# A change to a kernel

A Trainium2 kernel in Tile. Each change is traced through the code before it is run; then its result is given, and at the end why.

## The inputs

From the reference program:

~~~python
kernel_name = 'mk_gnn_preln_d1_gnn_r8_1a4c0d'
_drawn_inputs = setup_inputs
def setup_inputs(seed: int=0):
    np.random.seed(seed)
    _w = jnp.asarray
    def _rec_inputs():
        import jax
        import jax.numpy as jnp
        _gk = jax.random.key(seed)
        x = -0.0005121 + 1.001 * jax.random.normal(jax.random.fold_in(_gk, 1), (6250, 64), jnp.float32)
        _s = jax.random.randint(jax.random.fold_in(_gk, 2), (100000,), 0, 6250, jnp.int32)
        _d = jax.random.randint(jax.random.fold_in(_gk, 3), (100000,), 0, 6250, jnp.int32)
        _loop = jnp.arange(6250, dtype=jnp.int32)
        src = jnp.concatenate([_s, _d, _loop])
        dst = jnp.concatenate([_d, _s, _loop])
        _o = jnp.argsort(dst, stable=True)
        src = src[_o]
        dst = dst[_o]
        edge_attr_64 = -8.16379e-05 + 0.999858 * jax.random.normal(jax.random.fold_in(_gk, 12), (206250, 64), jnp.float32)
        return (x, src, dst, edge_attr_64)
    x, src, dst, edge_attr_64 = _rec_inputs()
    def _L0_gnn_setup():
        import jax, jax.numpy as jnp
        import numpy as np
        N_NODES = 6250
        N_EDGES = 200000
        HID = 64
        key = jax.random.key(seed)
        ks = jax.random.split(key, 8)
        node_feat = jax.random.normal(ks[0], (N_NODES, HID), dtype=jnp.float32)
        edge_feat = jax.random.normal(ks[1], (N_EDGES, HID), dtype=jnp.float32)
        src = jax.random.randint(ks[2], (N_EDGES,), 0, N_NODES, dtype=jnp.int32)
        dst = jax.random.randint(ks[3], (N_EDGES,), 0, N_NODES, dtype=jnp.int32)
        s1 = 1.0 / np.sqrt(HID)
        s2 = 1.0 / np.sqrt(2 * HID)
        W1 = jax.random.uniform(ks[4], (HID, 2 * HID), jnp.float32, -s1, s1)
        b1 = jax.random.uniform(ks[5], (2 * HID,), jnp.float32, -s1, s1)
        W2 = jax.random.uniform(ks[6], (2 * HID, HID), jnp.float32, -s2, s2)
        b2 = jax.random.uniform(ks[7], (HID,), jnp.float32, -s2, s2)
        return {'node_feat': node_feat, 'edge_feat': edge_feat, 'src': src, 'dst': dst, 'W1': W1, 'b1': b1, 'W2': W2, 'b2': b2}
    _L0_gnn_all = _L0_gnn_setup()
    _L0_gnn_in = {k: v for k, v in _L0_gnn_all.items() if k in ('W1', 'b1', 'W2', 'b2')}
    del _L0_gnn_all
    return {'x': x, 'src': src, 'dst': dst, 'edge_attr_64': edge_attr_64, 'L0_gnn_W1': _L0_gnn_in['W1'], 'L0_gnn_b1': _L0_gnn_in['b1'], 'L0_gnn_W2': _L0_gnn_in['W2'], 'L0_gnn_b2': _L0_gnn_in['b2']}
def setup_inputs(seed=0):
    import zlib
    import numpy as np
    out = dict(_drawn_inputs(seed))
    spreads = {}
    factors = {'L0_gnn_b1': 7.07, 'L0_gnn_b2': 3.761}
    for name, (base, spread) in spreads.items():
        noise = np.random.default_rng([zlib.crc32(name.encode()), seed]).standard_normal(out[name].shape)
        drawn = base * np.exp(spread * noise) if base else spread * noise
        out[name] = jnp.asarray(drawn.astype(out[name].dtype))
    for name, factor in factors.items():
        out[name] = (out[name] * factor).astype(out[name].dtype)
    return out
~~~

## The kernel

This version passes the check below. Parts that the changes do not touch are left out, as marked.

~~~python
from contextlib import ExitStack
import concourse.bass as bass
import concourse.tile as tile
from concourse import mybir
from concourse.bass import ds
from concourse.masks import make_identity
from concourse._compat import with_exitstack
F32 = mybir.dt.float32
BF16 = mybir.dt.bfloat16
I32 = mybir.dt.int32
I16 = mybir.dt.int16
AF = mybir.ActivationFunctionType
OP = mybir.AluOpType
AX = mybir.AxisListType
PSUM = bass.MemoryType.PSUM
P = 128
N = 6250
E = 206250
D = 64
# ... lines 20 to 22 left out
J = 8
G = -(-E // (P * J))
GN = 256
GB = 2
W = 42
CN = 42
JQ = 4
JP = 3
CT = JQ * JP
CE = CT * P
CQ = JP * P
QS = (0, 8, 19, 21)
WQ = 21
QP = 32
assert WQ <= QP and JQ * QP == 128 and QS[-1] + WQ == CN
# ... lines 38 to 44 stand in the diff
LO_BITS = 7
# ... lines 46 to 60 stand in the diff
FAR = 16383
ST = 6
STEPS = BT // ST
# ... lines 64 to 70 stand in the diff
NR = GN * P * J // L1 // P
# ... lines 72 to 87 stand in the diff
    dram = ctx.enter_context(tc.tile_pool(name="dram", bufs=1, space=bass.MemoryType.DRAM))
    ps = ctx.enter_context(tc.tile_pool(name="ps", bufs=2, space=PSUM))
    work = ctx.enter_context(tc.tile_pool(name="work", bufs=2))
    small = ctx.enter_context(tc.tile_pool(name="small", bufs=1))
    table = dram.tile([HI * P, D], F32, name="table")
    packed = dram.tile([QA * 2 * P * J, 1], I32, name="packed")
# ... lines 94 to 100 stand in the diff
    order = tc.manual_schedule()
    order.__enter__()
    firsts_i = small.tile([P, NR], I32, name="firsts_i")
    nc.sync.dma_start(firsts_i.unsqueeze(2), dst_g.rearrange("q h (r k) -> q (h r) k", k=L1)[:, :, 0:1])
    src = pr.tile([P, GA * J], I32, name="src")
    nc.scalar.dma_start(src, src_t[:, :GA * J])
    dstn = pr.tile([P, 2, P * J], I32, name="dstn")
    nc.sync.dma_start(dstn, dst_g)
    firstp_i = small.tile([1, GP], I32, name="firstp_i")
    nc.scalar.dma_start(firstp_i.rearrange("o (q h k) -> o q h k", h=2, k=1),
                        dst_g[GA // 2:G // 2, :, 0:1].unsqueeze(0))
    xl = consts.tile([P, HI + 1, D], F32, tag="x", name="xl")
    nc.sync.dma_start(xl[:, :HI - 1, :], x[:N - N % P, :].rearrange("(h l) d -> l h d", l=P))
    nc.gpsimd.memset(xl[:, HI - 1, :], 0.0)
    nc.sync.dma_start(xl[:N % P, HI - 1, :], x[N - N % P:, :])
# ... lines 116 to 132 left out
    nc.gpsimd.iota(iota_hw, pattern=[[HW, IC + 1]], base=0, channel_multiplier=0,
                   allow_small_or_imprecise_dtypes=True)
    iota_v = pr.tile([P, P], F32, name="iota_v")
    nc.gpsimd.iota(iota_v, pattern=[[V, P]], base=-HW, channel_multiplier=0,
                   allow_small_or_imprecise_dtypes=True)
    nfirst = small.tile([P, IC], F32, name="nfirst")
    nc.gpsimd.iota(nfirst, pattern=[[HW, IC]], base=0, channel_multiplier=V,
                   allow_small_or_imprecise_dtypes=True)
    ident = consts.tile([P, P], F32, name="ident")
    make_identity(nc, ident)
    iota = consts.tile([P, WR], F32, name="iota")
    nc.gpsimd.iota(iota, pattern=[[1, WR]], base=0, channel_multiplier=0,
                   allow_small_or_imprecise_dtypes=True)
    iota_lo = consts.tile([P, P], BF16, name="iota_lo")
    nc.gpsimd.iota(iota_lo, pattern=[[1, P]], base=0, channel_multiplier=0,
                   allow_small_or_imprecise_dtypes=True)
# ... lines 149 to 153 left out
    for k, of in enumerate((1.0 - W, 0.5, WQ - 0.5, SPAN - 0.5)):
        nc.gpsimd.memset(edge_w[:, k:k + 1], of)
    needed = small.tile([1, GP], F32, name="needed")
    nc.gpsimd.iota(needed, pattern=[[31, GP]], base=NEED_P, channel_multiplier=0,
                   allow_small_or_imprecise_dtypes=True)
    begins_i = pr.tile([P, NC], I32, name="begins_i")
    nc.gpsimd.iota(begins_i, pattern=[[CV, NC]], base=P, channel_multiplier=-1)
    row_e = small.tile([1, JQ], F32, name="row_e")
    nc.gpsimd.iota(row_e, pattern=[[CQ, JQ]], base=0, channel_multiplier=0, allow_small_or_imprecise_dtypes=True)
# ... lines 163 to 167 left out
    nc.gpsimd.iota(iota_q, pattern=[[CN, CQ]], base=CN - 1, channel_multiplier=0)
    select = consts.tile([P, W], F32, name="select")
    nc.gpsimd.memset(select, 1.0)
    for q in range(JQ):
        part = select[q * QP:(q + 1) * QP, :]
        nc.gpsimd.affine_select(part, part, pattern=[[1, W]], compare_op=OP.is_equal, fill=0.0, base=-QS[q],
                                channel_multiplier=-1)
        nc.gpsimd.affine_select(part, part, pattern=[[0, W]], compare_op=OP.is_ge, fill=0.0, base=WQ - 1,
                                channel_multiplier=-1)
# ... lines 177 to 193 left out
    nc.vector.tensor_tensor(less, rest.unsqueeze(2).to_broadcast([P, NR, P]),
                            iota_v.unsqueeze(1).to_broadcast([P, NR, P]), op=OP.is_lt)
    pf = ps.tile([P, IC], F32, tag="po", name="pf", bufs=1)
# ... lines 197 to 200 left out
    nc.vector.tensor_scalar(row, pf, float(P * NR - 1), 0.0, op0=OP.add, op1=OP.max)
    row_i = small.tile([P, IC], I32, name="row_i")
    nc.vector.tensor_copy(row_i, row)
    middle = small.tile([P, IC], F32, name="middle")
    nc.vector.tensor_scalar(middle, row, float(L1), float(L1 // 2), op0=OP.mult, op1=OP.add)
    nhalf = small.tile([P, IC], F32, name="nhalf")
    nc.vector.tensor_scalar(nhalf, nfirst, -1.0, 0.5, op0=OP.mult, op1=OP.add)
    def gather(rows, source, index, op=OP.bypass):
        nc.gpsimd.indirect_dma_start(out=rows, out_offset=None, in_=source,
                                     in_offset=bass.IndirectOffsetOnAxis(ap=index, axis=0), compute_op=op)
    first = small.tile([P, IC, 3], F32, name="first")
    first_i = small.tile([P, IC], I32, name="first_i")
    rows_of = {}
    def fetch_row(i):
        rows_of[i] = small.tile([P, L1], I32, name="rows", bufs=6)
        gather(rows_of[i], dst_g.rearrange("q h (r k) -> (q h r) k", k=L1), row_i[:, i:i + 1])
    def seek(i0, n):
        for i in range(i0, i0 + n):
            inrow = small.tile([P, L1], BF16, name="inrow", bufs=2)
            nc.scalar.activation(inrow, rows_of[i], AF.Sign, bias=nhalf[:, i:i + 1], accum_out=first[:, i, 1:2])
    def place(i0, n):
        to = first[:, i0:i0 + n, 0]
        nc.vector.scalar_tensor_tensor(to, first[:, i0:i0 + n, 1], -0.5, middle[:, i0:i0 + n],
                                       op0=OP.mult, op1=OP.add)
        nc.vector.tensor_scalar(first_i[:, i0:i0 + n], to, float(EA), None, op0=OP.min)
    rel = consts.tile([P, NT * RC, JQ, JP], BF16, name="rel")
    dst_p = consts.tile([P, GP, J], I32, name="dst_p")
    rel_p = dst_p.bitcast(F32)
    base_i = consts.tile([1, G], I32, name="base_i")
    row2 = small.tile([P, G], F32, name="row2")
    begins = small.tile([P, NC], F32, name="begins")
    starts_i = small.tile([1, NC], I32, name="starts_i")
    cols = small.tile([P, NT + 1], F32, name="cols")
    cols_i = small.tile([P, NT], I32, name="cols_i")
    known = {}
    def chunk_starts(c0, c1, tag="po", bufs=1):
        px = ps.tile([P, GN], F32, tag=tag, name="pstart", bufs=bufs)
        for i in range(IC):
            a, z = max(-(-i * P // CV), c0), min(-(-(i + 1) * P // CV), c1)
            if a < z:
                nc.tensor.matmul(px[:1, a - c0:z - c0], first[:, i, 0:1], begins[:, a:z], start=True, stop=True)
        known["s", c0] = px
    def chunk_rows(c0, c1):
        px = known.pop(("s", c0))
        s = starts[:, c0:c1]
        nc.vector.tensor_scalar(s, px[:1, :c1 - c0], float(G * P * J - CE), None, op0=OP.min)
        nc.vector.tensor_copy(starts_i[:, c0:c1], s)
    def chunk_columns(t0, t1, tag="po", bufs=1):
        px = ps.tile([P, NT + 1], F32, tag=tag, name="pcols", bufs=bufs)
        n = (t1 - t0) * RC
        assert n <= JP * RC
        quarters = late.tile([P, JP * RC, JQ], F32, tag="dstq", bufs=2, name="quarters")[0:1, :n]
        nc.vector.tensor_tensor(quarters, starts[:, t0 * RC:t1 * RC].unsqueeze(2).to_broadcast([1, n, JQ]),
                                row_e.unsqueeze(1).to_broadcast([1, n, JQ]), op=OP.add)
        rows = [(t, quarters[:, (t - t0) * RC:(t - t0 + 1) * RC, :]) for t in range(t0, t1)]
        if t0 == 0:
            rows.append((NT, row_n))
        for t, of in rows:
            nc.tensor.matmul(px[:, t:t + 1], of.rearrange("o c q -> o (c q)"), ones[0:1, 0:1], start=True, stop=True)
        known["t", t0] = px
    def chunk_index(t0, t1):
        px = known.pop(("t", t0))
        nc.vector.tensor_copy(cols_i[:, t0:t1], px[:, t0:t1])
        nc.vector.tensor_scalar(cols[:, t0:t1], px[:, t0:t1], -float(CN), float(CN * EA), op0=OP.mult, op1=OP.add)
        if t0 == 0:
            nc.vector.tensor_copy(cols[:, NT:], px[:, NT:])
    pvs = {}
    dsts = {}
    def fetch_dst(t):
        dsts[t] = late.tile([P, CQ], I32, tag="dstq", bufs=2, name="dstq")
        gather(dsts[t], dst_g.rearrange("q h (k o) -> (q h k) o", o=1), cols_i[:, t:t + 1])
    def chunk_nodes(t):
        dst = dsts.pop(t)
        relq = dst.bitcast(F32)
        nc.vector.tensor_scalar(relq, dst, cols[:, NT:], float(CN * RC * t), op0=OP.subtract, op1=OP.subtract)
        nc.vector.scalar_tensor_tensor(relq, iota_q, cols[:, t:t + 1], relq, op0=OP.subtract, op1=OP.max)
        known["n", t] = relq
    def chunk_turn(t):
        relq = known.pop(("n", t)).rearrange("r (p k) -> r k p", k=JP)
        pt = ps.tile([P, JP, P], F32, tag="po", name="pdst", bufs=1)
        for k in range(JP):
            nc.tensor.transpose(pt[:, k, :], relq[:, k, :], ident)
        nc.scalar.activation(rel[:, t * RC:(t + 1) * RC].rearrange("p c q k -> p (c q) k"),
                             pt.rearrange("p k r -> p r k"), AF.Copy)
# ... lines 285 to 289 left out
    for b in range(NW):
        c0, c1 = (start[b] // CN, min(start[b + 1], NS) // CN)
        units += [(b, c, min(c1 - c, GB)) for c in range(c0, c1, GB)]
    assert sum(n for _, _, n in units) == NC
    def load(u):
        if u >= len(units):
            return
        _, c, n = units[u]
        at = nc.values_load_multi_w_load_instructions(
            starts_i[0:1, c:c + n], engines=[mybir.EngineType.SP], min_val=0, max_val=G * P * J - CE,
            skip_runtime_bounds_check_because="sums of edges before, at most that by a min")[1]
        feats[u] = [work.tile([P, CT, D], F32, name="feat", bufs=4) for _ in range(n)]
        for k in range(n):
            nc.sync.dma_start(feats[u][k].rearrange("p (q k) d -> p q (k d)", q=JQ),
                              edge[ds(at[k], CE), :].rearrange("(q p k) d -> p q (k d)", p=P, k=JP))
    hot_of = {}
# ... lines 306 to 312 stand in the diff
                                iota[:, :WQ].unsqueeze(1).to_broadcast([P, n * CT, WQ]), op=OP.is_equal)
    def chunk_sum(u):
        n = units[u][2]
        hot, feat = hot_of.pop(u), feats.pop(u)
        for i in range(n):
            for k in range(JP):
                for q in range(JQ):
                    j = q * JP + k
                    nc.tensor.matmul(bank[q * QP:q * QP + WQ, i * D:(i + 1) * D], hot[:, i, j, :], feat[i][:, j, :],
                                     start=(k == 0), stop=(k == JP - 1))
        by_node[u] = work.tile([P, GB, D], F32, name="by_node")
        nc.scalar.activation(by_node[u][:, :n].rearrange("p c d -> p (c d)"), bank[:, :n * D], AF.Copy)
        load(u + 2)
    def chunk_place(u):
        b, c, n = units[u]
        o = (NX * V if b == SB else 0) - start[b]
        of = by_node.pop(u)
        for i in range(n):
            a = (c + i) * CN + o
            nc.tensor.matmul(pvs[b][0][i * D:(i + 1) * D, a:a + CN], of[:, i, :], select, start=False, stop=False)
    to_add = []
    done_at = [0] * G
    def add_sums():
        for g, pa in to_add:
            for b in range(GB):
                done_at[g + b] = max(made)
                to = agg[:, ds(bases.pop(g + b), W)]
                nc.vector.tensor_tensor(to, to, pa[:, b, :], op=OP.add)
# ... lines 341 to 356 stand in the diff
        got = nc.values_load_multi_w_load_instructions(
            base_i[0:1, g:g + n], engines=[mybir.EngineType.DVE], min_val=0, max_val=N - 1,
            skip_runtime_bounds_check_because="clamped to 0 .. N - 1 where base_i is written")[1]
        bases.update({g + i: got[i] for i in range(n)})
    xh = xl[:, :HI, :]
    stat = late.tile([P, 4, HI], F32, name="stat")
    mean, var, rs, t = (stat[:, k, :] for k in range(4))
    thirds = [(0, 16), (16, 32), (32, HI)]
    squares = {}
    def wide(a, h0, h1):
        return a[:, h0:h1].unsqueeze(2).to_broadcast([P, h1 - h0, D])
    def norm_mean():
        nc.vector.tensor_reduce(mean, xh, AX.X, OP.add)
        nc.vector.tensor_scalar(mean, mean, 1.0 / D, None, op0=OP.mult)
# ... lines 371 to 382 stand in the diff
    def norm_scale():
        nc.vector.reciprocal(rs, t)
        nc.vector.tensor_tensor(t, rs, rs, op=OP.mult)
        nc.vector.tensor_tensor(t, t, var, op=OP.mult)
        nc.vector.tensor_scalar(t, t, -0.5, 1.5, op0=OP.mult, op1=OP.add)
        nc.vector.tensor_tensor(rs, rs, t, op=OP.mult)
# ... lines 389 to 395 stand in the diff
        nc.vector.tensor_tensor(xh[:, h0:h1], xh[:, h0:h1], h3[:, h0:h1, :D], op=OP.subtract)
        nc.scalar.activation(h3[:, h0:h1, D:2 * D], xh[:, h0:h1], AF.Copy)
    def norm_c(k):
        h0, h1 = thirds[k]
        nc.vector.tensor_tensor(h3[:, h0:h1, 2 * D:], xh[:, h0:h1], h3[:, h0:h1, D:2 * D], op=OP.subtract)
    for i in range(6):
        fetch_row(i)
# ... lines 403 to 405 left out
    for h in range(2):
        pt = ps.tile([P, J, P], F32, tag="pc", name="psrc")
        for j in range(J):
            nc.tensor.transpose(pt[:GA // 2, j, :], srcv[:, :, h, j], ident)
        nc.scalar.activation(srcl[:GA // 2, h].rearrange("q p j -> q j p"), pt[:GA // 2], AF.Copy)
    firstp = small.tile([1, GP], F32, name="firstp")
    nc.vector.tensor_copy(firstp, firstp_i)
    pe = ps.tile([P, GP], F32, tag="po", name="pe", bufs=1)
# ... lines 414 to 416 left out
    nc.vector.tensor_scalar(begins, begins_i, 0, None, op0=OP.is_equal)
# ... lines 418 to 422 left out
    seek(0, 6)
    norm_mean()
    place(0, 3)
    for i in range(6, 11):
        fetch_row(i)
    for k in range(3):
        norm_center(k)
        seek(6 + k, 1)
    place(3, 3)
    for k in range(3):
# ... lines 433 to 439 stand in the diff
    nc.sync.dma_start(w1s[:D, :], w1)
    nc.sync.dma_start(w1s[D:, :], w1)
    w2s = consts.tile([HID, D], F32, name="w2s")
    nc.sync.dma_start(w2s, w2)
    b1s = consts.tile([HID, 1], F32, name="b1s")
    nc.sync.dma_start(b1s, b1.rearrange("(p o) -> p o", o=1))
    b2s = consts.tile([NP, D], F32, name="b2s")
    nc.sync.dma_start(b2s, b2.partition_broadcast(NP))
# ... lines 448 to 453 stand in the diff
    behind = small.tile([P, IC], F32, name="behind")
    words_of = {}
    def fetch_words(i0, n, p, index):
        words_of[i0] = late.tile([P, 2, SLOTS + 1], I32, name="words", bufs=2)
        for i in range(n):
            gather(words_of[i0][:p, i, :], packed[:, :], index[i])
    def fetch_pair(i0):
        n = min(2, IC - i0)
        fetch_words(i0, n, P, [first_i[:, i:i + 1] for i in range(i0, i0 + n)])
    unpacked = {}
    def unpack(i0, n, p, base):
        words = words_of.pop(i0)
        klo = late.tile([P, 2, SLOTS], I32, name="klo")
        khi = late.tile([P, 2, SLOTS + 1], I32, name="khi")
        nc.vector.tensor_scalar(klo[:p, :n], words[:p, :n, :SLOTS], P - 1, None, op0=OP.bitwise_and)
        nc.vector.tensor_scalar(khi[:p, :n], words[:p, :n], LO_BITS, None, op0=OP.logical_shift_right)
        klof = klo.bitcast(F32)
        nc.scalar.activation(klof[:p, :n], klo[:p, :n], AF.Copy)
        khif = late.tile([P, 2, SLOTS + 1], F32, name="khif")
        nc.vector.tensor_tensor(khif[:p, :n], khi[:p, :n], base.unsqueeze(2).to_broadcast([p, n, SLOTS + 1]),
                                op=OP.subtract)
        unpacked[i0] = klof, khif
    def turn(i0, n, p, cols):
        klof, khif = unpacked.pop(i0)
        pk = ps.tile([P, 2, 2, P], F32, tag="po", name="pk", bufs=1)
        for i in range(n):
            nc.tensor.transpose(pk[:, 0, i, :p], klof[:p, i, :], ident[:p, :p])
            nc.tensor.transpose(pk[:, 1, i, :p], khif[:p, i, :SLOTS], ident[:p, :p])
        pk = pk.rearrange("s k i p -> s k (i p)")
        for a, z, col in cols:
            nc.scalar.activation(keys[:, :, col:col + z - a, :],
                                 pk[:, :, a:z].unsqueeze(3).to_broadcast([P, 2, z - a, 2]), AF.Copy)
        if i0 < IC:
            nc.scalar.activation(behind[:, i0:i0 + n], khif[:, :n, SLOTS], AF.Copy)
    def unpack_pair(i0):
        n = min(2, IC - i0)
        unpack(i0, n, P, nbase[:, i0:i0 + n])
    def turn_pair(i0):
        n = min(2, IC - i0)
        end = min(n * P, NWIN - i0 * P)
        mid = min(max(SB * BT - i0 * P, 0), end)
        turn(i0, n, P, [(a, z, i0 * P + a + o) for a, z, o in ((0, mid, 0), (mid, end, NX)) if a < z])
    second_n = consts.tile([1, NX], I32, name="second_n")
    second_b = small.tile([NX, 1], F32, name="second_b")
    def second_flags():
        fl = small.tile([P, 3, IC], F32, name="fl")
        rank, tmp, one = (fl[:, k, :] for k in range(3))
        flag = small.tile([P, IC], BF16, name="flag")
        nc.vector.tensor_scalar(tmp, behind, 0.0, None, op0=OP.is_ge)
        nc.vector.scalar_tensor_tensor(flag, behind, float(SPAN), tmp, op0=OP.is_lt, op1=OP.mult)
        nc.vector.tensor_scalar(first[:, :, 2], first[:, :, 0], float(SLOTS), float(EA), op0=OP.add, op1=OP.min)
        nc.vector.tensor_scalar(first[:, :, 1], nbase, float(SPAN), None, op0=OP.add)
        nc.vector.tensor_scalar(one, nfirst, float(DUMP), None, op0=OP.subtract)
        prk = ps.tile([P, IC], F32, tag="po", name="prk", bufs=1)
        nc.tensor.matmul(prk, below, flag, start=True, stop=False)
        for i in range(IC - 1):
            nc.tensor.matmul(prk[:, i + 1:], onesb, flag[:, i:i + 1].to_broadcast([P, IC - 1 - i]),
                             start=False, stop=(i == IC - 2))
# ... lines 512 to 518 stand in the diff
        px, pn = pxn[:, :2], pxn[:, 2:]
        for i in range(IC):
            nc.tensor.matmul(px[:NX, :], pick[:, i, :], first[:, i, 1:3], start=(i == 0), stop=(i == IC - 1))
        for i in range(IC):
            nc.tensor.matmul(pn[:1, :], one[:, i:i + 1], pick[:, i, :], start=(i == 0), stop=(i == IC - 1))
        return lambda: second_words(px, pn)
    def second_words(px, pn):
        second_i = small.tile([NX, 1], I32, name="second_i")
        nc.vector.tensor_copy(second_i, px[:NX, 1:2])
        nc.vector.tensor_scalar(second_b, px[:NX, 0:1], float(SPAN), None, op0=OP.subtract)
        nc.vector.tensor_scalar(second_n, pn[:1, :], float(DUMP), float(DUMP), op0=OP.add, op1=OP.min)
        queue.insert(0, (WORDS_US / 2, lambda: fetch_words(IC, 1, NX, [second_i[:, :]])))
# ... lines 531 to 543 stand in the diff
        nc.vector.tensor_reduce(bad[:, 6:9], bad[:, :6].rearrange("p (n k) -> p n k", k=2), AX.X, OP.add)
        nc.vector.tensor_tensor(needed, row2[0:1, GA:], needed, op=OP.is_lt)
        nc.vector.tensor_reduce(found[:, 3:4], needed, AX.X, OP.max)
        pb = ps.tile([P, 3], F32, tag="po", name="pb", bufs=1)
        nc.tensor.matmul(pb, ones, bad[:, 6:9], start=True, stop=True)
        known["b"] = pb
    odd_i = small.tile([1, 1], I32, name="odd_i")
    def limits_found():
        pb = known.pop("b")
        nc.vector.tensor_scalar(found[:, 0:1], pb[:1, 0:1], 0.0, None, op0=OP.is_gt)
        nc.vector.tensor_scalar(found[:, 1:3], pb[:1, 1:3], 2.0 * EA, None, op0=OP.not_equal)
        nc.vector.tensor_reduce(found[:, 4:5], found[:, :4], AX.X, OP.add)
        nc.vector.tensor_copy(odd_i, found[:, 4:5])
# ... lines 557 to 563 stand in the diff
            for k, (hot, iota_k) in enumerate(zip(hots, (iota_lo, iota_key))):
                m = hot.shape[2] // 2
                nc.vector.tensor_tensor(
                    hot.rearrange("p t (m o) -> p t m o", o=2),
                    iota_k.rearrange("p (m o) -> p m o", o=2).unsqueeze(1).to_broadcast([P, 2 * ST, m, 2]),
                    keys[:, k, t:t + 2 * ST, :].unsqueeze(2).to_broadcast([P, 2 * ST, m, 2]), op=OP.is_equal)
        hot_lo, hot_key = (hot[:, s % 2 * ST:(s % 2 + 1) * ST, :] for hot in hots)
        pc = ps.tile([P, 2, 512], F32, tag="pc", name="pc")
        for j in range(ST):
            k, m = divmod(j, ST // 2)
            nc.tensor.matmul(pc[:, k, m * K:(m + 1) * K], hot_lo[:, j, :], hot_key[:, j, :K],
                             start=True, stop=True)
        nc.scalar.activation(
# ... lines 577 to 606 stand in the diff
        n = min(4, NX - k)
        node = nc.values_load_multi_w_load_instructions(
            second_n[0:1, k:k + n], engines=[mybir.EngineType.DVE], min_val=0, max_val=DUMP,
            skip_runtime_bounds_check_because="sums of a node's number and 0, at most DUMP by a min")[1]
        for j in range(n):
            to = agg[:, ds(node[j], V)]
            nc.vector.tensor_tensor(to, to, tail[:, (k + j) * V:(k + j + 1) * V], op=OP.add)
    xs = consts.tile([P, HI + 1, D], F32, tag="x", name="xs")[:NP].rearrange("p (b k) d -> p b k d", k=2)
    assert 2 * NB == HI + 1
    def residual(b0, b1):
        b = b0
        while b < b1:
            z = b + 1
            while z < b1 and pairs[z] == pairs[b]:
# ... lines 621 to 634 left out
        ph = ps.tile([P, BN], F32, tag="po", name="ph", bufs=1)
# ... lines 636 to 639 left out
        po = ps.tile([P, 2, D], F32, tag="po", name="po", bufs=1)
# ... lines 641 to 652 left out
    def load_h(g):
        parts_of[g] = work.tile([P, J, D], F32, name="pfeat", bufs=4)
        nc.sync.dma_start(parts_of[g].rearrange("p j d -> p (j d)"),
                          edge[g * P * J:(g + 1) * P * J, :].rearrange("(p j) d -> p (j d)", j=J))
    queue = []
    pool = [0.0]
    def fetch_h(g):
        if g not in parts_of:
            load_h(g)
        for j in range(J):
            queue.append((GATHER_US, lambda j=j: gather(
                parts_of[g][:, j, :], table[:, :], src_p[:, (g - GA) * J + j:(g - GA) * J + j + 1], OP.add)))
        queue.append((0.0, lambda: fetched.setdefault(g, pool[0])))
    fetched = {}
    def pool_until(us):
        while queue and pool[0] <= us:
            cost, f = queue.pop(0)
            pool[0] += cost
            f()
    def features_h(g):
        read_bases(g, GB)
        sum_groups(g, [parts_of.pop(g + b) for b in range(GB)])
        for b in range(GB):
            if g + 4 + b < G:
                fetch_h(g + 4 + b)
    fetch_pair(0)
    for g in range(GA, GA + 2):
        load_h(g)
    for i in range(11, IC):
# ... lines 682 to 687 stand in the diff
    chunk_columns(0, 2, "pc", 2)
    turn_pair(0)
    seek(9, 3)
# ... lines 691 to 740 stand in the diff
    def clock(n):
        return n * HEAD_US if n < STEPS else STEPS * HEAD_US + (n - STEPS) * STEP_US
# ... lines 743 to 749 stand in the diff
    def at(step, f, *a):
        later.setdefault(step, []).append(lambda: f(*a))
# ... lines 752 to 764 stand in the diff
        def f():
            add_sums()
            for m in range(NW, NB):
                if (start[m + 1] + 30) * (E / N) <= upto * P * J and m not in queued:
# ... lines 769 to 776 stand in the diff
        if b >= 2 and s == 5:
# ... lines 778 to 790 stand in the diff
        if n >= 3:
            if h_next < G and fetched.get(h_next + 1, 1e9) + LAND_US <= clock(n):
                features_h(h_next)
# ... lines 794 to 800 stand in the diff
        for f in later[n]:
            f()
    add_sums()
    add_products(NW - 2)
    rest = ready + [NW - 2]
    final = [u for u, unit in enumerate(units) if unit[0] == NW - 1]
    for u in final[:2]:
        chunk_hot(u)
    parts = max(2 * len(rest), len(final) + 1) + 2
    for k in range(parts):
        multiply(NW - 1, (k + 1) / parts if k < parts - 1 else 1.0 - 1.0 / HI)
        if k < len(final):
            if k + 2 < len(final):
                chunk_hot(final[k + 2])
            chunk_sum(final[k])
# ... lines 816 to 843 left out
    with tc.If(odd > 0):
# ... lines 845 to 848 left out
        for which in (OP.min, OP.max):
            nc.vector.tensor_reduce(top, dst2, AX.X, which)
            diag2 = work.tile([P, P, 2], F32, tag="feat", bufs=4, name="diag2")
            nc.vector.tensor_tensor(diag2, ident.unsqueeze(2).to_broadcast([P, P, 2]),
                                    top.unsqueeze(1).to_broadcast([P, P, 2]), op=OP.mult)
            pe2 = ps.tile([P, GN], F32, tag="po", name="pe2", bufs=1)
            nc.tensor.matmul(pe2, ones, diag2.rearrange("p q h -> p (q h)"), start=True, stop=True)
            if which == OP.min:
                nc.vector.tensor_copy(row2, pe2[:, :G])
                nc.vector.tensor_scalar(base_i, row2[0:1, :], 0.0, float(N - 1), op0=OP.max, op1=OP.min)
        wide = small.tile([1, G], F32, name="wide")
        nc.vector.tensor_tensor(wide, pe2[0:1, :G], row2[0:1, :], op=OP.subtract)
        wide_i = small.tile([1, G], I32, name="wide_i")
        nc.vector.tensor_scalar(wide_i, wide, float(WR), None, op0=OP.add)
        nc.vector.tensor_scalar(wide_i, wide_i, WR_BITS, None, op0=OP.arith_shift_right)
        with tc.For_i(0, G, 1) as g:
            feat = work.tile([P, J, D], F32, tag="pfeat", bufs=4, name="feat2")
            hsrc = work.tile([P, J, D], F32, tag="pfeat", bufs=4, name="hsrc")
            nc.sync.dma_start(feat.rearrange("p j d -> p (j d)"),
                              edge.rearrange("(g p j) d -> g p (j d)", p=P, j=J)[ds(g, 1), :, :]
# ... lines 869 to 874 stand in the diff
            nc.vector.tensor_tensor(left, dst_1, row2[:, ds(g, 1)].to_broadcast([P, J]), op=OP.subtract)
            for j in range(J):
                gather(hsrc[:, j, :], table[:, :], index[:, j:j + 1])
            first_n = nc.values_load(base_i[0:1, ds(g, 1)], engines=[mybir.EngineType.DVE],
                                     min_val=0, max_val=N - 1)
            more = nc.values_load(wide_i[0:1, ds(g, 1)], min_val=0, max_val=N // WR + 1)
            with tc.For_i(0, more, 1) as w:
                hot = work.tile([P, J, WR], F32, tag="hotr", bufs=1, name="hotr")
                nc.vector.tensor_tensor(hot, left.unsqueeze(2).to_broadcast([P, J, WR]),
                                        iota.unsqueeze(1).to_broadcast([P, J, WR]), op=OP.is_equal)
                nc.vector.tensor_scalar(left, left, float(WR), None, op0=OP.subtract)
                pr2 = ps.tile([D, WR], F32, tag="po", name="pr2", bufs=1)
                for j in range(J):
                    nc.tensor.matmul(pr2, feat[:, j, :], hot[:, j, :], start=(j == 0), stop=False)
                    nc.tensor.matmul(pr2, hsrc[:, j, :], hot[:, j, :], start=False, stop=(j == J - 1))
                at = nc.s_assert_within(first_n + w * WR, 0, N + W - 1)
# ... lines 891 to 894 left out
def kernel(x, src, dst, edge_attr_64, L0_gnn_W1, L0_gnn_b1, L0_gnn_W2, L0_gnn_b2):
# ... lines 896 to 919 left out
    args = [nc.dram_tensor(f"in_{k}", a.shape, mybir.dt.from_np(a.dtype), kind="ExternalInput").ap()
            for k, a in arrays.items()]
    args.append(nc.dram_tensor("out_y", (N, D), F32, kind="ExternalOutput").ap())
# ... lines 923 to 926 left out
~~~

## The check

Each version is built for the chip and then run in the instruction-level simulator with its race detector on. The run must end, and the outputs must be finite and agree with the reference within bounds. A version can fail by a data race, a semaphore race, a deadlock, NaN or inf, wrong values, a read of memory that it has not written, or a refusal by the build. The simulator fills memory that was never written with NaN and refuses most reads of bytes that still belong to an earlier tile. Tile gives a tile its slot at its first write; tiles of one tag take their slots in the order in which the code first writes them, while other ready work may be reordered; a deadlock over slots is found when the kernel is built.

## Change 1, to the kernel above

~~~diff
--- before.py
+++ after.py
@@ -38,7 +38,7 @@
 WR = 128
 WR_BITS = 7
 ACOLS = N + W + WR
-GP = 26
+GP = 24
 GA = G - GP
 EA = GA * P * J
 HI = 49
@@ -46,15 +46,15 @@
 V = 3
 SLOTS = 128
 K = V * HI
-NX = 14
+NX = 12
 BT = 84
 BN = V * BT
 NW = 22
-NWIN = NW * BT - NX
+NWIN = NW * BT
 NS = NWIN * V
 IC = -(-NWIN // P)
 NB = NW - (NS - N) // BN
-SB = 6
+SB = 8
 DST_BITS = 13
 KEY_BITS = DST_BITS - LO_BITS
 SPAN = V << KEY_BITS
@@ -64,7 +64,7 @@
 assert STEPS % 2 == 0
 NC = NS // CN
 CV = CN // V
-assert NC * CN == NS and BN % CN == 0 and NX * V == CN and CV * V == CN
+assert NC * CN == NS and BN % CN == 0 and CV * V == CN and NX % ST == 0
 RC = P // JQ
 NT = -(-NC // RC)
 L1 = 256
@@ -72,16 +72,16 @@
 QA = 96
 assert QA > GA // 2
 DUMP = N + 2
-HEAD_US = 2.0
-STEP_US = 1.45
-GATHER_US = 2.05
-WORDS_US = 2.5
+HEAD_US = 1.7
+STEP_US = 1.35
+GATHER_US = 2.12
+WORDS_US = 2.6
 LAND_US = 4.0
 NEED_P = N - 31 * GP - 6
 @with_exitstack
 def gnn_kernel(ctx: ExitStack, tc: tile.TileContext, x, src_t, dst_t, dst_g, edge, w1, b1, w2, b2, out):
     nc = tc.nc
-    start = [b * BN - (NX * V if b > SB else 0) for b in range(NB)] + [N]
+    start = [b * BN for b in range(NB)] + [N]
     pairs = [(start[b + 1] - start[b]) // 2 for b in range(NB)]
     assert max(pairs) == NP and 2 * sum(pairs) == N
     consts = ctx.enter_context(tc.tile_pool(name="consts", bufs=1))
@@ -94,7 +94,7 @@
     agg = consts.tile([P, ACOLS], F32, name="sums")
     keys = consts.tile([P, 2, NWIN + NX, 2], BF16, name="keys")
     h3 = consts.tile([P, HI, 3 * D], BF16, name="h3")
-    counts = [consts.tile([P, HI, BN], BF16, name="counts0")]
+    counts = [consts.tile([P, HI, BN + NX * V], BF16, name="counts0")]
     late = ctx.enter_context(tc.tile_pool(name="late", bufs=1))
     pools = [tc.tile_pool(name=n, bufs=1, reuse_waits="tile") for n in ("lists", "other")]
     pr = pools[0].__enter__()
@@ -306,7 +306,7 @@
     by_node = {}
     def chunk_hot(u):
         _, c, n = units[u]
-        hot_of[u] = work.tile([P, 2688 // 4], F32, name="hot")[:, :GB * CT * WQ].rearrange("p (c j w) -> p c j w", c=GB, j=CT)
+        hot_of[u] = work.tile([P, GB, CT, WQ], F32, name="hot")
         nc.vector.tensor_tensor(hot_of[u][:, :n].rearrange("p c j w -> p (c j) w"),
                                 rel[:, c:c + n].rearrange("p c q k -> p (c q k)").unsqueeze(2)
                                 .to_broadcast([P, n * CT, WQ]),
@@ -341,16 +341,15 @@
         to_add.clear()
     def sum_groups(g, tiles):
         pa = bank[:, :GB * W].rearrange("p (b w) -> p b w", b=GB)
-        hot = work.tile([P, GB, J, W], F32, tag="hot", name="hotp")
-        nc.vector.tensor_tensor(hot, rel_p[:, g - GA:g - GA + GB, :].unsqueeze(3).to_broadcast([P, GB, J, W]),
-                                iota[:, :W].unsqueeze(1).unsqueeze(1).to_broadcast([P, GB, J, W]),
-                                op=OP.is_equal)
         for b in range(GB):
+            hot = work.tile([P, J, W], F32, tag="hot", name="hotp")
+            nc.vector.tensor_tensor(hot, rel_p[:, g - GA + b, :].unsqueeze(2).to_broadcast([P, J, W]),
+                                    iota[:, :W].unsqueeze(1).to_broadcast([P, J, W]), op=OP.is_equal)
             for j in range(J):
                 k = j % 2 * D
-                nc.tensor.matmul(pa[k:k + D, b, :], tiles[b][:, j, :], hot[:, b, j, :],
+                nc.tensor.matmul(pa[k:k + D, b, :], tiles[b][:, j, :], hot[:, j, :],
                                  start=(j < 2), stop=(j >= J - 2))
-        sum_p = work.tile([P, GB, W], F32, name="sum_p")
+        sum_p = work.tile([P, GB, W], F32, name="sum_p", bufs=1)
         nc.scalar.activation(sum_p, pa, AF.Copy)
         to_add.append((g, sum_p))
     def read_bases(g, n):
@@ -371,12 +370,13 @@
     def norm_center(k):
         h0, h1 = thirds[k]
         nc.vector.tensor_tensor(xh[:, h0:h1], xh[:, h0:h1], wide(mean, h0, h1), op=OP.subtract)
-        part = late.tile([P, HI // 3 + 1, D], F32, name="part", bufs=2)
-        nc.scalar.activation(part[:, :h1 - h0], xh[:, h0:h1], AF.Square)
+        part = counts[0].rearrange("p h n -> p (h n)").bitcast(F32)[:, h0 * D:h1 * D]
+        part = part.rearrange("p (h d) -> p h d", d=D)
+        nc.scalar.activation(part, xh[:, h0:h1], AF.Square)
         squares[k] = part
     def norm_var(k):
         h0, h1 = thirds[k]
-        nc.vector.tensor_reduce(var[:, h0:h1], squares.pop(k)[:, :h1 - h0], AX.X, OP.add)
+        nc.vector.tensor_reduce(var[:, h0:h1], squares.pop(k), AX.X, OP.add)
     def norm_root():
         nc.vector.tensor_scalar(var, var, 1.0 / D, EPS, op0=OP.mult, op1=OP.add)
         nc.scalar.activation(t, var, AF.Sqrt)
@@ -389,7 +389,7 @@
     def norm_h(k):
         h0, h1 = thirds[k]
         nc.vector.scalar_tensor_tensor(xh[:, h0:h1], xh[:, h0:h1], 0.0, wide(rs, h0, h1), op0=OP.max, op1=OP.mult)
-        nc.sync.dma_start(table[h0 * P:h1 * P, :].rearrange("(h l) d -> l h d", l=P), xh[:, h0:h1])
+        nc.sync.dma_start(table.rearrange("(l h) d -> l h d", l=P)[:, h0:h1, :], xh[:, h0:h1])
         nc.scalar.activation(h3[:, h0:h1, :D], xh[:, h0:h1], AF.Copy)
     def norm_b(k):
         h0, h1 = thirds[k]
@@ -433,7 +433,7 @@
         norm_var(k)
     norm_root()
     pools[0].__exit__(None, None, None)
-    counts.append(ctx.enter_context(pools[1]).tile([P, HI, BN], BF16, name="counts1"))
+    counts.append(ctx.enter_context(pools[1]).tile([P, HI, BN + NX * V], BF16, name="counts1"))
     nbase = small.tile([P, IC], F32, name="nbase")
     nc.vector.tensor_scalar(nbase, nfirst, float(1 << KEY_BITS), None, op0=OP.mult)
     w1s = consts.tile([P, HID], F32, name="w1s")
@@ -448,6 +448,10 @@
     src_p = consts.tile([P, GP * J], I32, name="src_p")
     nc.sync.dma_start(src_p, src_t[:, GA * J:])
     nc.sync.dma_start(dst_p, dst_t.rearrange("p (g j) -> p g j", j=J)[:, GA:, :])
+    def table_rows(index, tmp):
+        nc.vector.tensor_scalar(tmp, index, LO_BITS, None, op0=OP.logical_shift_right)
+        nc.vector.tensor_scalar(index, index, P - 1, None, op0=OP.bitwise_and)
+        nc.vector.scalar_tensor_tensor(index, index, float(HI), tmp, op0=OP.mult, op1=OP.add)
     def find_groups():
         nc.vector.tensor_scalar(base_i[:, GA:], row2[0:1, GA:], 0.0, float(N - 1), op0=OP.max, op1=OP.min)
         nc.vector.tensor_tensor(rel_p, dst_p, row2[:, GA:].unsqueeze(2).to_broadcast([P, GP, J]), op=OP.subtract)
@@ -512,7 +516,7 @@
         return lambda: second_ranks(flag, prk, rank, one)
     def second_ranks(flag, prk, rank, one):
         nc.vector.scalar_tensor_tensor(rank, prk, 1.0, flag, op0=OP.add, op1=OP.mult)
-        pick = late.tile([P, IC, NX], F32, tag="part", bufs=2, name="pick")
+        pick = late.tile([P, IC, NX], F32, tag="part", name="pick")
         nc.vector.tensor_tensor(pick, rank.unsqueeze(2).to_broadcast([P, IC, NX]),
                                 iota[:, 1:NX + 1].unsqueeze(1).to_broadcast([P, IC, NX]), op=OP.is_equal)
         pxn = ps.tile([P, 2 + NX], F32, tag="po", name="pxn", bufs=1)
@@ -531,13 +535,13 @@
     bad = small.tile([P, 9], F32, name="bad")
     found = small.tile([1, 5], F32, name="found")
     def outside(k):
-        over = late.tile([P, 2048], BF16, tag="part", name="over", bufs=2)[:, :GP * J]
+        over = late.tile([P, NWIN + NX], BF16, tag="part", name="over")[:, :GP * J]
         nc.scalar.activation(over, rel_p.rearrange("p g j -> p (g j)"), AF.Relu, scale=1.0 if k else -1.0,
                              bias=edge_w[:, 0:1] if k else 0.0, accum_out=bad[:, k:k + 1])
     def inside(n):
         which, k = divmod(n, 2)
         a = (keys[:, 1, :, 0], rel[:, :NC].rearrange("p c q k -> p (c q k)"))[which]
-        over = late.tile([P, 2048], BF16, tag="part", name="over", bufs=2)[:, :a.shape[1]]
+        over = late.tile([P, NWIN + NX], BF16, tag="part", name="over")[:, :a.shape[1]]
         nc.scalar.activation(over, a, AF.Sign, scale=-1.0 if k else 1.0,
                              bias=edge_w[:, (1, 3 - which)[k]:(2, 4 - which)[k]], accum_out=bad[:, n + 2:n + 3])
     def limits():
@@ -557,7 +561,7 @@
     made = [0, 0]
     hots = []
     def count(b, s):
-        t = b * BT + s * ST
+        t = b * BT + s * ST + (NX if b > SB else 0)
         if s % 2 == 0:
             hots[:] = [work.tile([P, 2 * ST, P], BF16, name="hot_lo"),
                        work.tile([P, 2 * ST, K + 1], BF16, name="hot_key")]
@@ -577,30 +581,39 @@
             counts[b % 2][:, :, s * ST * V:(s + 1) * ST * V].rearrange("p h (k m) -> p h k m", k=2),
             pc[:, :, :ST // 2 * K].rearrange("p k (m h) -> p h k m", h=HI), AF.Copy)
     def open_pv(b, clear=False):
-        pvs[b] = [ps.tile([P, GN], F32, tag="pv", name="pv")[:, :BN], 0, clear]
+        pvs[b] = [ps.tile([P, 512], F32, tag="pv", name="pv")[:, :BN + (NX * V if b == SB else 0)], 0, clear, 0, HI]
         if clear:
             nc.tensor.matmul(pvs[b][0], onesb, zerob.to_broadcast([P, BN]), start=True, stop=False)
     def multiply(b, upto):
         if b not in pvs:
             open_pv(b)
-        pv, done, clear = pvs[b]
+        done = pvs[b][1]
         while done < 2 * HI and (done + max(done - HI, 0) * -0.5) < upto * 1.5 * HI:
-            h = done % HI
-            if done < HI:
-                nc.tensor.matmul(pv, h3[:, h, :2 * D], counts[b % 2][:, h, :], start=(h == 0 and not clear), stop=False)
-            else:
-                k = h % 2 * D
-                nc.tensor.matmul(pv[k:k + D, :], h3[:, h, 2 * D:], counts[b % 2][:, h, :], start=False,
-                                 stop=(h >= HI - 2))
+            product(b, done)
             done += 1
         pvs[b][1] = done
+    def multiply_to(b, wide, narrow):
+        for k, n in ((3, wide), (4, HI + narrow)):
+            while pvs[b][k] < n:
+                product(b, pvs[b][k])
+                pvs[b][k] += 1
+        pvs[b][1] = pvs[b][3] + pvs[b][4] - HI
+    def product(b, i):
+        pv, _, clear = pvs[b][:3]
+        h = i % HI
+        of = counts[b % 2][:, h, :pv.shape[1]]
+        if i < HI:
+            nc.tensor.matmul(pv, h3[:, h, :2 * D], of, start=(h == 0 and not clear), stop=False)
+        else:
+            k = h % 2 * D
+            nc.tensor.matmul(pv[k:k + D, :], h3[:, h, 2 * D:], of, start=False, stop=(h >= HI - 2))
     tail = work.tile([P, NX * V], F32, name="tail", bufs=1)
     def add_products(b):
-        pv, done, _ = pvs.pop(b)
+        pv, done = pvs.pop(b)[:2]
         assert done == 2 * HI
         o = NX * V if b == SB else 0
         at = agg[:, start[b]:]
-        nc.vector.tensor_tensor(at[:, :BN - o], at[:, :BN - o], pv[:, o:], op=OP.add)
+        nc.vector.tensor_tensor(at[:, :BN], at[:, :BN], pv[:, o:], op=OP.add)
         if b == SB:
             nc.vector.tensor_copy(tail, pv[:, :o])
     def add_seconds(k):
@@ -682,6 +695,8 @@
         fetch_row(i)
     place(6, 3)
     chunk_starts(0, 2 * RC, "pc", 2)
+    src_hi = late.tile([P, NWIN + NX], BF16, tag="part", name="src_hi").bitcast(I32)[:, :GP * J]
+    table_rows(src_p, src_hi)
     unpack_pair(0)
     chunk_rows(0, 2 * RC)
     load(0)
@@ -691,50 +706,51 @@
     norm_scale()
     chunk_index(0, 2)
     fetch_dst(0)
-    fetch_dst(1)
+    for k in range(3):
+        norm_h(k)
+    load(1)
+    for g in range(GA + 2, GA + 4):
+        load_h(g)
     todo = {}
     def then(k, f):
         todo[k] = f()
     before = {
-        0: [lambda: norm_h(0)],
-        1: [lambda: norm_h(1), lambda: seek(12, 3)],
-        2: [lambda: norm_h(2), lambda: load(1), lambda: load_h(GA + 2), lambda: load_h(GA + 3),
-            lambda: [fetch_h(g) for g in range(GA, GA + 4)]],
-        3: [lambda: chunk_nodes(0), lambda: place(9, 3)],
-        4: [lambda: place(12, 3), lambda: chunk_turn(0), lambda: open_pv(0, True)],
-        6: [lambda: norm_b(0)],
-        8: [lambda: norm_b(1)],
-        10: [lambda: norm_b(2)],
-        11: [find_groups, lambda: chunk_nodes(1)],
-        12: [lambda: chunk_turn(1)],
+        1: [lambda: seek(12, 3), lambda: chunk_nodes(0)],
+        2: [lambda: [fetch_h(g) for g in range(GA, GA + 4)], lambda: chunk_turn(0)],
+        3: [lambda: place(9, 3), lambda: open_pv(0, True)],
+        5: [lambda: place(12, 3)],
+        7: [lambda: norm_b(0)],
+        9: [lambda: norm_b(1)],
+        11: [lambda: norm_b(2)],
+        13: [find_groups],
         15: [lambda: norm_c(0)],
         17: [lambda: norm_c(1)],
         19: [lambda: norm_c(2)],
-        52: [lambda: chunk_starts(2 * RC, NC)],
-        56: [lambda: chunk_rows(2 * RC, NC), lambda: chunk_columns(2, NT)],
-        60: [lambda: chunk_index(2, NT)],
-        61: [lambda: then(0, second_flags)],
-        64: [lambda: then(1, todo[0])],
-        68: [lambda: todo[1]()],
-        76: [lambda: unpack(IC, 1, NX, second_b)],
-        78: [lambda: turn(IC, 1, NX, [(0, NX, SB * BT)])],
-        88: [lambda: outside(0)],
-        90: [lambda: outside(1)],
-        104: [lambda: inside(0)],
-        106: [lambda: inside(1)],
-        108: [lambda: inside(2)],
-        110: [lambda: inside(3)],
-        114: [limits],
-        118: [limits_found],
+        64: [lambda: chunk_starts(2 * RC, NC)],
+        68: [lambda: chunk_rows(2 * RC, NC), lambda: chunk_columns(2, NT)],
+        71: [lambda: chunk_index(2, NT)],
+        92: [lambda: then(0, second_flags)],
+        95: [lambda: then(1, todo[0])],
+        99: [lambda: todo[1]()],
+        107: [lambda: unpack(IC, 1, NX, second_b)],
+        109: [lambda: turn(IC, 1, NX, [(0, NX, SB * BT)])],
+        110: [lambda: outside(0)],
+        112: [lambda: outside(1)],
+        116: [lambda: inside(0)],
+        118: [lambda: inside(1)],
+        120: [lambda: inside(2)],
+        122: [lambda: inside(3)],
+        126: [limits],
+        130: [limits_found],
     }
-    assert SB * STEPS > 78
+    assert SB * STEPS > 109
     for k in range(1, (IC + 1) // 2):
-        n = 6 * k
-        before.setdefault(n - 2, []).append(lambda k=k: queue.insert(0, (WORDS_US, lambda: fetch_pair(2 * k))))
-        before.setdefault(n + 6, []).append(lambda k=k: unpack_pair(2 * k))
-        before.setdefault(n + 7, []).append(lambda k=k: turn_pair(2 * k))
-    for t in range(2, NT):
-        n = 80 + 4 * t
+        n = 12 + 10 * k
+        before.setdefault(n - 10, []).append(lambda k=k: queue.insert(0, (WORDS_US, lambda: fetch_pair(2 * k))))
+        before.setdefault(n, []).append(lambda k=k: unpack_pair(2 * k))
+        before.setdefault(n + 1, []).append(lambda k=k: turn_pair(2 * k))
+    for t in range(1, NT):
+        n = 24 if t == 1 else 64 + 4 * t
         before.setdefault(n, []).append(lambda t=t: queue.insert(0, (GATHER_US, lambda: fetch_dst(t))))
         before.setdefault(n + 8, []).append(lambda t=t: chunk_nodes(t))
         before.setdefault(n + 9, []).append(lambda t=t: chunk_turn(t))
@@ -743,7 +759,12 @@
     for i, b in enumerate(range(0, NB, 5)):
         before.setdefault(60 + 12 * i, []).append(lambda b=b: residual(b, b + 5))
         before.setdefault(70 + 12 * i, []).append(lambda b=b: add_b2(b, b + 5))
-    last = NW * STEPS
+    steps = [(b, s) for b in range(NW) for s in range(STEPS + (NX // ST if b == SB else 0))]
+    first_step = [steps.index((b, 0)) for b in range(NW)]
+    last = len(steps)
+    SUMS, PLACES = (3, 7, 11), (7, 11, 13)
+    narrow_at = sorted(set(SUMS + PLACES))
+    wide_at = [s for s in range(1, STEPS) if s not in narrow_at]
     ready = []
     queued = set()
     later = {}
@@ -752,13 +773,18 @@
     def mlp(m, n):
         for k, f in ((0, mlp_hidden), (2, mlp_product), (6, mlp_add), (7, mlp_store)):
             at(n + k, f, m)
+    places = {}
     for u, (b, c, _) in enumerate(units):
         i = u - min(v for v in range(u + 1) if units[v][0] == b)
-        n = (b + 1) * STEPS + 1 + 4 * i if b else 5 + 3 * i
-        if b < NW - 1:
-            at(n, chunk_hot, u)
-            at(n, chunk_sum, u)
-            at(n + 1, chunk_place, u)
+        if b == 0:
+            at(5 + 3 * i, chunk_hot, u)
+            at(5 + 3 * i, chunk_sum, u)
+            at(6 + 3 * i, chunk_place, u)
+        elif b < NW - 1:
+            n = first_step[b + 1]
+            places[n + PLACES[i]] = u
+            at(n + SUMS[i], chunk_hot, u)
+            at(n + SUMS[i], chunk_sum, u)
     h_next = GA
     def add_later(n):
         upto = h_next
@@ -769,8 +795,7 @@
                     queued.add(m)
                     ready.append(m)
         at(n, f)
-    for n in range(last):
-        b, s = divmod(n, STEPS)
+    for n, (b, s) in enumerate(steps):
         for f in before.get(n, []):
             f()
         count(b, s)
@@ -778,13 +803,19 @@
             add_products(b - 2)
             if b - 2 > SB:
                 ready.append(b - 2)
-        if b >= 1 and s >= 1:
+        if b == 1 and s >= 1:
             multiply(b - 1, s / (STEPS - 1))
-        if b - 2 == SB and 6 <= s < 10:
+        if b >= 2 and 1 <= s < STEPS:
+            if b - 1 not in pvs:
+                open_pv(b - 1)
+            if n in places:
+                chunk_place(places.pop(n))
+            multiply_to(b - 1, *(-(-HI * sum(k <= s for k in of) // len(of)) for of in (wide_at, narrow_at)))
+        if b - 2 == SB and 6 <= s < 6 + -(-NX // 4):
             add_seconds((s - 6) * 4)
-            if s == 9:
+            if s == 5 + -(-NX // 4):
                 ready[:0] = range(SB + 1)
-        if s in (0, 7) and ready:
+        if s in (0, 8) and ready:
             mlp(ready.pop(0), n)
         for f in later.pop(n, []):
             f()
@@ -794,7 +825,7 @@
                 h_next += GB
                 add_later(n + 5)
             if n == 3:
-                pool[0] = clock(n)
+                pool[0] = clock(n - 1)
             pool_until(clock(n) + LAND_US)
     pool_until(2 * last * STEP_US)
     for n in sorted(later):
@@ -869,6 +900,8 @@
                               .rearrange("o p f -> (o p) f"))
             index = work.tile([P, J], I32, name="index", bufs=1)
             nc.sync.dma_start(index, src_t[:, ds(g * J, J)])
+            index_hi = work.tile([P, J], I32, name="index_hi", bufs=1)
+            table_rows(index, index_hi)
             dst_1 = work.tile([P, J], I32, name="dst_1", bufs=1)
             nc.sync.dma_start(dst_1, dst_t[:, ds(g * J, J)])
             left = work.tile([P, J], F32, name="left", bufs=1)
~~~

### Trace

1. Hunks in order.
 - Constants: GP 24, NX 12, NWIN 1848, SB 8. Clock constants change, and `start` loses its shift.
 - `counts` becomes 288 wide.
 - `chunk_hot` and `sum_groups` change tiles of tag "hot"; `sum_p` gets bufs=1.
 - The norm squares move into `counts[0]`.
 - The rows of `table` are permuted, and `table_rows` remaps `src_p` and `index`.
 - Tag "part" goes to bufs=1.
 - `count`, `open_pv`, `product` and `add_products` are reworked for a wide block SB, and `multiply_to` is added.
 - The schedule dictionary, the `steps` list, `places` and `add_seconds` change.

2. Constants. G = 202, GA = 178, EA = 182272, and QA = 96 > 89. NS = 5544, NC = 132, CV = 14, 12 % 6 = 0, IC = 15, NT = 5. NB = 22 - (-706)//252 = 25. `start` is 252b, then 6250: 24 pairs of 126 plus 101 is 3125, so the sum assert holds, and the largest pair is 126 as before. `dst_g[GA // 2:G // 2]` gives 12·2 = 24 = GP. `SB * STEPS > 109` is 112 > 109.

3. Do the groups still cover what the windows leave? Edge EA falls near node 5523, with a spread of about 4 nodes, and NS is 5544. NEED_P = 5500, and group 178+i begins near 5523+31i. A draw outside these limits raises `odd` and takes the general path. The split holds.

4. Key columns. `t = b * BT + s * ST + (NX if b > SB else 0)`. Block 0 starts at 0. Block 8 runs 16 steps from 672 to 768. Block 9 starts at 768. Block 21 ends at 1764+12+84 = 1860, the size of `keys`. `turn_pair` splits at 672 and shifts the upper part by 12; the seconds go to 672..684. The last pair writes 56 windows, up to 1860. All 1860 are written before `inside(0)` at 116.

5. Are keys there in time? `turn_pair(2k)` is at 13+10k: 256 windows more at 23, 512 on at 33, the last at 83. Count needs column 256 at step 42 and 512 near step 84. Every margin is positive. Seconds: flags at 92, after the last `behind` at 83; words queued at 99, unpack at 107, turn at 109, and count reads 672 at step 112. Front insertion makes the fetch run within a couple of steps, because `pool` overshoots by at most one gather.

6. Do `dsts.pop` and `words_of.pop` find their entries? t=1 is queued at 24 and popped at 32; t=2 is queued at 72, after `chunk_index` at 71, and popped at 80. At 72 the fetch of pair 14 is queued as well; both together cost 4.7 µs against 8 steps of 1.35. No missing key results.

7. Tag "dstq" with two slots: t=4 may be gathered at step 80 into the slot of t=2, whose transposes are emitted at 81. Is that a cycle? Pool waits for PE; PE's transposes need only `chunk_nodes(2)`, emitted at 80 before the pool queue is served, so neither PE nor DVE waits on that gather. The kept tail has the same shape: `chunk_hot(final[k + 2])` precedes `chunk_sum(final[0])` with two "hot" slots, and still resolves across engines.

8. The single "po" slot. Held spans: 64–68, 68–71, 92–95, 95–99, 126–130. Turns fall at 63, 73, 83 and at 81, 85, 89, 109; none is inside a span. The MLP starts at block 10, step 142 or later. With `s in (0, 8)`, a product falls at 10, before the next hidden stage at 14. No reversed order is seen; the bodies of residual and the MLP are partly left out.

9. Products. `wide_at` has 9 entries, `narrow_at` is [3, 7, 11, 13]. At s=1 wide goes to ceil(49/9) = 6 and narrow to 0, so h=0 with start=True comes first and clears the bank, then sets every column on all quadrants. At s=7 wide is 28 and narrow 25. At s=12 wide is 49; at s=13 narrow is 49, and done = 98, as `assert done == 2 * HI` demands. The Trainium skill's PSUM page says a matmul without `first_mm` accumulates where the bit is set; `chunk_place` at 7, 11 and 13 comes after that start, so it adds.

10. Units. Blocks have 6 chunks, hence 3 units, matching SUMS and PLACES. A unit of block b is summed at s = 3, 7, 11 of block b+1 and placed at 7, 11, 13, where pvs[b] is open. At s=7 the place pops `by_node` before the next sum. Block 0 places at 6, 9, 12, after `open_pv(0, True)` at step 3. Block 21 stays with the tail.

11. Block 8 in PSUM. pv has 288 columns, 1152 bytes of a 2 KiB bank. `chunk_place` reaches at most 252+36. `pv[:, o:]` is 252 wide against `at[:, :BN]`; tail takes 36. `add_seconds` runs at s = 6, 7, 8 with k = 0, 4, 8. Blocks 0..8 become ready only after s=8. At most two pv are live: b-2 is popped at s=5, while b-1 is opened at s=1.

12. Counts. Block 8 writes 18·16 = 288 columns. Other blocks read only `:pv.shape[1]` = 252, so no unwritten column is read. Squares use 3136 of 7056 floats in `counts[0]`, are reduced by `norm_var` before counting begins, and lie in the same tile, so dependencies cover the later overwrite.

13. The table. Node n = 128h+l now lies in row 49l+h. `table_rows` gives (n & 127)·49 + (n >> 7), the same row, at most 127·49+48 = 6271. Values stay far below 2^24, so fp32 arithmetic is exact. Both gathers from `table` that are printed, `fetch_h` and the fallback, use remapped indices; `src_p` is loaded before the remap, `index_hi` is written before use. The three `norm_h` writes precede the first gather and follow `norm_scale`.

14. Tag "part": `src_hi` 192 words, then `pick` (720 bytes, used at 95), then `over` (192, 1860 or 1584 of 1860 columns). Uses are disjoint in time.

15. `sum_p` with one slot: `add_later(n + 5)` frees it, and pairs are 16 gathers, about 34 µs, apart. `to_add` therefore holds one entry. The last pair finishes near 438 µs against clock 422, so it falls to the left-out tail; the earlier constants (457 against 454) left a pair there too.

16. Space. Growth: counts 2·3520, keys 96, `index_hi` 32. Savings: part 4960, hot 1344, `sum_p` 352, about 250 elsewhere. The net is near +256 bytes if `counts1` sets the peak; the total cannot be formed from the printed lines.

17. Weighing. No certain fault was met. The riskiest new access is the wide block SB together with the permuted table; `of = counts[b % 2][:, h, :pv.shape[1]]` and the last line of `table_rows` close these. The remaining doubt is SBUF space and unseen lines that use GA or NX. The forecast is that it passes.

Verdict before the run: it passes the check (chance of passing: 79 in 100).

### Result

The version passed the check. It also gave the right result on a Trainium2 chip.

## Why change 1 passed

A near version deadlocked:

~~~text
DeadlockException: Deadlock detected!
Tile feat_2972 (needed by I-2974, InstDMACopy from kernel.py::303) is waiting for a slot of tag 'feat' (without tag= or offset=, a tile's tag is its name) of pool 'work' (bufs=4); all of that tag's slots are held by feat_2619, feat_2620, feat_2740, feat_2741.
Tile pdst_2913 (needed by I-2914, InstMatmult from kernel.py::282) is waiting for a slot of tag 'po' of pool 'ps' (bufs=1); all of that tag's slots are held by pxn_2882.
[cut]
~~~

From that version to this one:

~~~diff
--- before.py
+++ after.py
@@ -213,5 +213,5 @@
     rows_of = {}
     def fetch_row(i):
-        rows_of[i] = small.tile([P, L1], I32, name="rows", bufs=5)
+        rows_of[i] = small.tile([P, L1], I32, name="rows", bufs=6)
         gather(rows_of[i], dst_g.rearrange("q h (r k) -> (q h r) k", k=L1), row_i[:, i:i + 1])
     def seek(i0, n):
@@ -727,12 +727,12 @@
         17: [lambda: norm_c(1)],
         19: [lambda: norm_c(2)],
-        52: [lambda: chunk_starts(2 * RC, NC)],
-        56: [lambda: chunk_rows(2 * RC, NC), lambda: chunk_columns(2, NT)],
-        60: [lambda: chunk_index(2, NT)],
-        84: [lambda: then(0, second_flags)],
-        87: [lambda: then(1, todo[0])],
-        91: [lambda: todo[1]()],
-        102: [lambda: unpack(IC, 1, NX, second_b)],
-        104: [lambda: turn(IC, 1, NX, [(0, NX, SB * BT)])],
+        64: [lambda: chunk_starts(2 * RC, NC)],
+        68: [lambda: chunk_rows(2 * RC, NC), lambda: chunk_columns(2, NT)],
+        71: [lambda: chunk_index(2, NT)],
+        92: [lambda: then(0, second_flags)],
+        95: [lambda: then(1, todo[0])],
+        99: [lambda: todo[1]()],
+        107: [lambda: unpack(IC, 1, NX, second_b)],
+        109: [lambda: turn(IC, 1, NX, [(0, NX, SB * BT)])],
         110: [lambda: outside(0)],
         112: [lambda: outside(1)],
@@ -744,5 +744,5 @@
         130: [limits_found],
     }
-    assert SB * STEPS > 104
+    assert SB * STEPS > 109
     for k in range(1, (IC + 1) // 2):
         n = 12 + 10 * k
@@ -751,5 +751,5 @@
         before.setdefault(n + 1, []).append(lambda k=k: turn_pair(2 * k))
     for t in range(1, NT):
-        n = 24 if t == 1 else 60 + 6 * t
+        n = 24 if t == 1 else 64 + 4 * t
         before.setdefault(n, []).append(lambda t=t: queue.insert(0, (GATHER_US, lambda: fetch_dst(t))))
         before.setdefault(n + 8, []).append(lambda t=t: chunk_nodes(t))
@@ -774,4 +774,5 @@
         for k, f in ((0, mlp_hidden), (2, mlp_product), (6, mlp_add), (7, mlp_store)):
             at(n + k, f, m)
+    places = {}
     for u, (b, c, _) in enumerate(units):
         i = u - min(v for v in range(u + 1) if units[v][0] == b)
@@ -782,5 +783,5 @@
         elif b < NW - 1:
             n = first_step[b + 1]
-            at(n + PLACES[i], chunk_place, u)
+            places[n + PLACES[i]] = u
             at(n + SUMS[i], chunk_hot, u)
             at(n + SUMS[i], chunk_sum, u)
@@ -808,4 +809,6 @@
             if b - 1 not in pvs:
                 open_pv(b - 1)
+            if n in places:
+                chunk_place(places.pop(n))
             multiply_to(b - 1, *(-(-HI * sum(k <= s for k in of) // len(of)) for of in (wide_at, narrow_at)))
         if b - 2 == SB and 6 <= s < 6 + -(-NX // 4):
~~~

The riskiest place is the `po` tag, with `bufs=1` and its holders spread over later steps. `second_ranks` opens `pxn`; `second_words` frees it only when `todo[1]()` runs.

In the near version those steps were 87 and 91, and `60 + 6 * t` put `chunk_turn(3)` at 78 + 9 = 87, appended behind `second_ranks`. The message names that pair: `pdst_2913` waits while `pxn_2882` holds `po`.

The cycle likely closes through `count`. PE stands at the transposes of step 87. DVE must build the `hot_lo` of step 90 before `second_words` at 91. With two slots it needs the one from step 86, which PE frees only in step 87. The `feat` wait is likely downstream, since `chunk_sum` is stuck on PE.

An overlap alone need not deadlock. There too `chunk_starts` at 52 held `po` to 56 across `turn_pair` at 53, which the printed part of the message does not name; `chunk_rows` precedes the `hot_lo` of 56.

Here `64 + 4 * t` puts the turns at 81, 85 and 89, the last `turn_pair` is at 83, and `second_flags` starts at 92, so the spans 92–95 and 95–99 contain no printed turn. The rule is from the message and the slot counts in the code.

The trace in hindsight. Step 8 decided it: its spans and turn steps recount correctly, and they are the places where the near version broke. Step 7 is false in "PE's transposes need only `chunk_nodes(2)`": they also need the single `po` slot, the very resource in the message. Step 15's "454" is `clock(308)`, past the last step; `clock(307)` is 28 + 293·1.45, about 453, still below 457. Step 8 on residual and the MLP, step 15 on the tail and step 16 on space rested on left-out lines; the build and run settle that the space fits and no slot deadlock remains.

To carry over. When steps of a hand-made schedule move, list for each single-slot PSUM tag the step that opens and the step that frees each tile, look for another writer of the tag between them, and then check whether the freeing engine can reach its read with the slots it has.
